# First full version of the fused WKV attention and Hadamard-ternary FFN kernel in raw Bass: five engine programs, hand-written semaphores and aliased on-chip buffers

A Trainium2 kernel in raw Bass, reviewed for correctness before it was run.

## The reference

~~~python
import numpy as np
import jax
import jax.numpy as jnp
def _softmax(x, axis=-1):
    return jax.nn.softmax(x, axis=axis)
def _gelu(x):
    return jax.nn.gelu(x, approximate=True)
def _silu(x):
    return jax.nn.silu(x)
def _sigmoid(x):
    return jax.nn.sigmoid(x)
def _layernorm(x, axis=-1, eps=1e-05):
    m = jnp.mean(x, axis=axis, keepdims=True)
    v = jnp.var(x, axis=axis, keepdims=True)
    return (x - m) / jnp.sqrt(v + eps)
def _scatter_add(tgt, idx, src, axis=0):
    return tgt.at[idx].add(src)
def _segment_sum(src, seg, n):
    return jax.ops.segment_sum(src, seg, n)
kernel_name = 'mk_xattn_ffn_d1_seqx_r2_6e91ce'
def setup_inputs(seed: int=0):
    np.random.seed(seed)
    _w = jnp.asarray
    def _rec_inputs():
        import jax
        import jax.numpy as jnp
        _rk = jax.random.key(seed)
        x = 0.000341 + 1 * jax.random.normal(jax.random.fold_in(_rk, 1), (8, 512, 1024), jnp.float32)
        _lenS = 512 - jax.random.randint(jax.random.fold_in(_rk, 7), (8,), 0, max(1, 512 // 4) + 1, jnp.int32)
        _lenS2 = 512 - jax.random.randint(jax.random.fold_in(_rk, 8), (8,), 0, max(1, 512 // 4) + 1, jnp.int32)
        _ctx_2048P = jax.random.normal(jax.random.fold_in(_rk, 11), (8, 16, 1024), jnp.float32)
        _ctx_2048c = jax.random.dirichlet(jax.random.fold_in(_rk, 511), 0.3 * jnp.ones((16,), jnp.float32), (8, 512))
        _ctx_2048t = jnp.einsum('bsk,bkd->bsd', _ctx_2048c, _ctx_2048P)
        _ctx_2048t = _ctx_2048t * jax.lax.rsqrt(jnp.mean(jnp.square(_ctx_2048t)) + 1e-12) * 0.953939
        ctx_2048 = -1.47943e-05 + 1.00017 * (_ctx_2048t + 0.3 * jax.random.normal(jax.random.fold_in(_rk, 611), (8, 512, 1024), jnp.float32))
        return (x, ctx_2048)
    x, ctx_2048 = _rec_inputs()
    def _L0_xattn_setup():
        import jax, jax.numpy as jnp
        import numpy as np
        def _wkv(time_decay, time_first, k, v):
            w = -jnp.exp(time_decay)
            u = time_first
            B, T, C = k.shape
            aa = jnp.zeros((B, C), dtype=k.dtype)
            bb = jnp.zeros((B, C), dtype=k.dtype)
            pp = jnp.full((B, C), -1e+38, dtype=k.dtype)
            def step(carry, kv_t):
                aa, bb, pp = carry
                kt, vt = kv_t
                ww = u + kt
                q = jnp.maximum(pp, ww)
                e1 = jnp.exp(pp - q)
                e2 = jnp.exp(ww - q)
                y_t = (e1 * aa + e2 * vt) / (e1 * bb + e2)
                ww2 = pp + w
                q2 = jnp.maximum(ww2, kt)
                e1b = jnp.exp(ww2 - q2)
                e2b = jnp.exp(kt - q2)
                new_carry = (e1b * aa + e2b * vt, e1b * bb + e2b, q2)
                return (new_carry, y_t)
            ks = jnp.transpose(k, (1, 0, 2))
            vs = jnp.transpose(v, (1, 0, 2))
            _, ys = jax.lax.scan(step, (aa, bb, pp), (ks, vs))
            return jnp.transpose(ys, (1, 0, 2))
        key = jax.random.key(seed)
        k1, k2, k3, k4 = jax.random.split(key, 4)
        B, T, C = (8, 512, 1024)
        return {'batch_size': B, 'seq_len': T, 'embedding_dim': C, 'time_decay': jax.random.normal(k1, (C,), dtype=jnp.float32), 'time_first': jax.random.normal(k2, (C,), dtype=jnp.float32), 'k': jax.random.normal(k3, (B, T, C), dtype=jnp.float32), 'v': jax.random.normal(k4, (B, T, C), dtype=jnp.float32)}
    _L0_xattn_all = _L0_xattn_setup()
    _L0_xattn_in = {k: v for k, v in _L0_xattn_all.items() if k in ('time_decay', 'time_first')}
    del _L0_xattn_all
    def _L0_ffn_setup():
        import jax, jax.numpy as jnp
        import numpy as np
        ACT_BITS = 8
        HIDDEN = 1024
        INTERMEDIATE = 2048
        EPS = 1e-05
        def fwht(x):
            shape = x.shape
            n = shape[-1]
            x = x.reshape(-1, n)
            h = 1
            while h < n:
                x = x.reshape(-1, n // (2 * h), 2, h)
                a, b = (x[:, :, 0, :], x[:, :, 1, :])
                x = jnp.stack((a + b, a - b), axis=2).reshape(-1, n)
                h *= 2
            return (x * (1.0 / np.sqrt(n))).reshape(shape)
        def _ste(x, q):
            return x + jax.lax.stop_gradient(q - x)
        def act_quant(x, bits):
            qb = float(2 ** (bits - 1) - 1)
            scale = qb / jnp.clip(jnp.max(jnp.abs(x), axis=-1, keepdims=True), EPS, None)
            q = jnp.clip(jnp.round(x * scale), -qb, qb) / scale
            return _ste(x, q)
        def weight_quant(w):
            scale = jnp.clip(jnp.mean(jnp.abs(w)), EPS, None)
            q = jnp.clip(jnp.round(w / scale), -1.0, 1.0) * scale
            return _ste(w, q)
        def hbitlinear(x, w, bits):
            xq = act_quant(fwht(x), bits)
            wq = weight_quant(w)
            return jnp.einsum('bsd,fd->bsf', xq, wq)
        key = jax.random.key(seed)
        k1, k2, k3 = jax.random.split(key, 3)
        hidden_states = jax.random.normal(k1, (4, 2048, HIDDEN), dtype=jnp.float32)
        w_up = jax.random.normal(k2, (INTERMEDIATE, HIDDEN), dtype=jnp.float32) * 0.02
        w_down = jax.random.normal(k3, (HIDDEN, INTERMEDIATE), dtype=jnp.float32) * 0.02
        return {'hidden_states': hidden_states, 'w_up': w_up, 'w_down': w_down}
    _L0_ffn_all = _L0_ffn_setup()
    _L0_ffn_in = {k: v for k, v in _L0_ffn_all.items() if k in ('w_up', 'w_down')}
    del _L0_ffn_all
    return {'x': x, 'ctx_2048': ctx_2048, 'L0_xattn_time_decay': _L0_xattn_in['time_decay'], 'L0_xattn_time_first': _L0_xattn_in['time_first'], 'L0_ffn_w_up': _L0_ffn_in['w_up'], 'L0_ffn_w_down': _L0_ffn_in['w_down']}
def reference(x, ctx_2048, L0_xattn_time_decay, L0_xattn_time_first, L0_ffn_w_up, L0_ffn_w_down):
    import jax
    import jax.numpy as jnp
    def _L0_xattn_ref(batch_size, seq_len, embedding_dim, time_decay, time_first, k, v):
        import jax, jax.numpy as jnp
        import numpy as np
        def _wkv(time_decay, time_first, k, v):
            w = -jnp.exp(time_decay)
            u = time_first
            B, T, C = k.shape
            aa = jnp.zeros((B, C), dtype=k.dtype)
            bb = jnp.zeros((B, C), dtype=k.dtype)
            pp = jnp.full((B, C), -1e+38, dtype=k.dtype)
            def step(carry, kv_t):
                aa, bb, pp = carry
                kt, vt = kv_t
                ww = u + kt
                q = jnp.maximum(pp, ww)
                e1 = jnp.exp(pp - q)
                e2 = jnp.exp(ww - q)
                y_t = (e1 * aa + e2 * vt) / (e1 * bb + e2)
                ww2 = pp + w
                q2 = jnp.maximum(ww2, kt)
                e1b = jnp.exp(ww2 - q2)
                e2b = jnp.exp(kt - q2)
                new_carry = (e1b * aa + e2b * vt, e1b * bb + e2b, q2)
                return (new_carry, y_t)
            ks = jnp.transpose(k, (1, 0, 2))
            vs = jnp.transpose(v, (1, 0, 2))
            _, ys = jax.lax.scan(step, (aa, bb, pp), (ks, vs))
            return jnp.transpose(ys, (1, 0, 2))
        assert seq_len <= 512
        return _wkv(time_decay, time_first, k, v)
    def _L0_ffn_ref(hidden_states, w_up, w_down):
        import jax, jax.numpy as jnp
        import numpy as np
        ACT_BITS = 8
        HIDDEN = 1024
        INTERMEDIATE = 2048
        EPS = 1e-05
        def fwht(x):
            shape = x.shape
            n = shape[-1]
            x = x.reshape(-1, n)
            h = 1
            while h < n:
                x = x.reshape(-1, n // (2 * h), 2, h)
                a, b = (x[:, :, 0, :], x[:, :, 1, :])
                x = jnp.stack((a + b, a - b), axis=2).reshape(-1, n)
                h *= 2
            return (x * (1.0 / np.sqrt(n))).reshape(shape)
        def _ste(x, q):
            return x + jax.lax.stop_gradient(q - x)
        def act_quant(x, bits):
            qb = float(2 ** (bits - 1) - 1)
            scale = qb / jnp.clip(jnp.max(jnp.abs(x), axis=-1, keepdims=True), EPS, None)
            q = jnp.clip(jnp.round(x * scale), -qb, qb) / scale
            return _ste(x, q)
        def weight_quant(w):
            scale = jnp.clip(jnp.mean(jnp.abs(w)), EPS, None)
            q = jnp.clip(jnp.round(w / scale), -1.0, 1.0) * scale
            return _ste(w, q)
        def hbitlinear(x, w, bits):
            xq = act_quant(fwht(x), bits)
            wq = weight_quant(w)
            return jnp.einsum('bsd,fd->bsf', xq, wq)
        h = hbitlinear(hidden_states, w_up, ACT_BITS)
        h = jnp.square(jax.nn.relu(h))
        return hbitlinear(h, w_down, ACT_BITS)
    x = x + _L0_xattn_ref(8, 512, 1024, L0_xattn_time_decay, L0_xattn_time_first, _layernorm(x, axis=-1), ctx_2048)
    x = x + _L0_ffn_ref(_layernorm(x, axis=-1), L0_ffn_w_up, L0_ffn_w_down)
    return x
_drawn_inputs = setup_inputs
def setup_inputs(seed=0):
    import zlib
    import numpy as np
    out = dict(_drawn_inputs(seed))
    spreads = {}
    factors = {}
    for name, (base, spread) in spreads.items():
        noise = np.random.default_rng([zlib.crc32(name.encode()), seed]).standard_normal(out[name].shape)
        drawn = base * np.exp(spread * noise) if base else spread * noise
        out[name] = jnp.asarray(drawn.astype(out[name].dtype))
    for name, factor in factors.items():
        out[name] = (out[name] * factor).astype(out[name].dtype)
    return out
~~~

## The kernel

A first version; none has passed the check yet.

The kernel runs the WKV recurrence for batch b+1 alongside the quantised FFN for batch b, in one software-pipelined loop over five engines. WKV becomes two hardware scans per channel block, with a Ln/Exp reciprocal refined by one Newton step. The Walsh-Hadamard transform is split into a 128-wide matmul, a DMA that deals channels across partitions, and a second small Hadamard matmul. Its DC coefficient is dropped in place of subtracting the layernorm mean, rounding uses a magic-number add, and the ternary weights stay resident in bf16.

~~~python
from contextlib import ExitStack
import numpy as np
import concourse.bass as bass
from concourse import mybir
F32 = mybir.dt.float32
BF16 = mybir.dt.bfloat16
ALU = mybir.AluOpType
ACT = mybir.ActivationFunctionType
AX_X = mybir.AxisListType.X
P = 128
EPS = 1e-5
QMAX = 127.0
MAGIC = 1.5 * 2.0**23
def ffn_wkv_program(nc, x, ctx, time_decay, time_first, w_up, w_down, h128, h16i8, h8i16, ident, out):
    B, T, C = x.shape
    F = w_up.shape[0]
    TT = T // P
    CC = C // P
    FC = F // P
    LX = P // CC
    LH = P // FC
    MX = P // LX
    MH = P // LH
    HALF = C // 2
    G2 = F // 512
    assert (T, TT, CC, FC, MX, MH) == (512, 4, 8, 16, 8, 16)
    es = ExitStack()
    with es:
        def sb(name, shape, dt=F32):
            return es.enter_context(nc.sbuf_tensor(name, shape, dt))
        def sem(name):
            return es.enter_context(nc.semaphore(name))
        bank = [es.enter_context(nc.psum_tensor(f"bank{i}", [P, 512], F32)) for i in range(6)]
        bank67 = es.enter_context(nc.psum_tensor("bank67", [P, 1024], F32))
        bank += [bank67[:, 0:512], bank67[:, 512:1024]]
        wupT = sb("wupT", [P, MX, F], BF16)
        wdnT = sb("wdnT", [P, MH, C], BF16)
        arena = sb("arena", [P, 24576])
        kb = arena[:, 0:4096].rearrange("p (t c) -> p t c", t=TT)
        x2row = arena[:, 4096:8192].rearrange("p (t c) -> p t c", t=TT)
        resid = arena[:, 8192:12288].rearrange("p (t c) -> p t c", t=TT)
        dealt_x = arena[:, 12288:16384].rearrange("p (m t) -> p m t", m=MX)
        dealt_h = arena[:, 16384:24576].rearrange("p (m t) -> p m t", m=MH)
        qxT = sb("qxT", [P, MX, T], BF16)
        xr = sb("xr", [P, 2, TT, P])
        vr = sb("vr", [P, 2, TT, P])
        front = sb("front", [P, 4096])
        e = front[:, 0:2048].rearrange("p (s a t) -> p s a t", s=2, a=2)
        nd = front[:, 2048:3072].rearrange("p (a t) -> p a t", a=2)
        q2 = front[:, 0:2048].rearrange("p (g n) -> p g n", g=G2)
        qx = front[:, 2048:3072].rearrange("p (g n) -> p g n", g=2)
        rec = front[:, 3072:3584]
        yT = front[:, 3584:4096]
        st = sb("st", [P, 2, T + 1])
        x2T = sb("x2T", [P, 2, T])
        zx = sb("zx", [P, 2, T])
        hbuf = sb("hbuf", [P, 4 * T])
        hr = hbuf[:, :].rearrange("p (s t) -> p s t", s=4)
        q2T = hbuf[:, :].bitcast(BF16).rearrange("p (s m t) -> p s m t", s=2, m=MH)
        zh = sb("zh", [P, 3, T])
        junk = zx
        H128 = sb("H128", [P, P])
        H16I8 = sb("H16I8", [P, P])
        H8I16 = sb("H8I16", [P, P])
        idf = sb("idf", [P, P])
        idb = sb("idb", [P, P], BF16)
        tdu = sb("tdu", [P, 2, CC])
        chan = sb("chan", [P, 6, CC])
        decay, negs, gain, esneg, upr = (chan[:, i, :] for i in range(5))
        stats = sb("stats", [P, TT, 2, 6])
        mv = sb("mv", [P, TT, 2])
        sm = sb("sm", [P, 24, TT])
        (lnv, r0, vpe, nra, rstd, nmr, axm, sqx, lnx, stdx, mxx, invx, sx, rx, vx, nrx, beta, e2,
         m2, inv2, s2, gam, amx2, alpha) = (sm[:, i, :] for i in range(24))
        a2p = sb("a2p", [P, G2])
        wsum = sb("wsum", [P, 2, 16])
        wsc = sb("wsc", [P, 2, 4])
        names = (
            "dve_passed pool_passed const_in ch_in negs_ready ch_step w_in w_abs w_tot w_scale w_cmp w_tern w_turn w_out idb_done "
            "kx_in bn_done k_stats k_ln k_nr k_done "
            "kT_done vT_done ek_ready ev_done scan_done nd_done ln_done rec_ready y0_done y_done yrow_done "
            "x2_done x2Tp_done x2T_ready zxp_done zx_ready copied "
            "up_done relu_ready sq_done lowh_done zh_ready "
            "g2_done amax2 s2_ready step2 gam_ready q2_ready q2Tp_done q2T_ready down_done out_done stored "
            "gx_done sumsq_done lnx_done std_ready stepx sx_ready qx_ready qxTp_done qxT_ready rx_ready beta_step"
        ).split()
        s = {n: sem(n) for n in names}
        v_in = [sem("v_in0"), sem("v_in1")]
        x_in = [sem("x_in0"), sem("x_in1")]
        dealx = [sem("dealx0"), sem("dealx1")]
        dealh = [sem("dealh0"), sem("dealh1"), sem("dealh2")]
        PER_H = [(FC - i + 2) // 3 for i in range(3)]
        hbm = {"x": x.rearrange("b (t p) c -> b p t c", p=P), "ctx": ctx.rearrange("b (t p) c -> b p t c", p=P),
               "out": out.rearrange("b (t p) c -> b p t c", p=P)}
        block = es.enter_context(nc.Block())
        def tern_tile(w, i):
            width = (C, F)[w]
            base = arena[:, 16384 + 1024 * (i % 2):16384 + 1024 * (i % 2) + width // 2]
            return base.bitcast(BF16)
        def cmp_tile(w, i):
            width = (C, F)[w]
            return arena[:, 18432 + 1024 * (i % 2):18432 + 1024 * (i % 2) + width // 2].bitcast(BF16)
        def iterations(eng, body):
            body(-1, True, False)
            with eng.Fori(0, B - 1) as b:
                body(b, True, True)
            body(B - 1, False, True)
        @block.sync
        def _(sp):
            for t, src in ((H128, h128), (H16I8, h16i8), (H8I16, h8i16), (idf, ident)):
                sp.dma_start(t[:, :], src).then_inc(s["const_in"], 16)
            with nc.allow_non_contiguous_dma("1024 channel constants, once"):
                sp.dma_start(tdu[:, 0, :], time_decay.rearrange("(i p) -> p i", p=P)).then_inc(s["ch_in"], 16)
                sp.dma_start(tdu[:, 1, :], time_first.rearrange("(i p) -> p i", p=P)).then_inc(s["ch_in"], 16)
            for w in range(2):
                src = (w_up, w_down)[w].rearrange("(n p) c -> n p c", p=P)
                n, width = src.shape[0], src.shape[2]
                if w == 1:
                    sp.wait_ge(s["w_tern"], 16)
                for i in range(0, n, 2):
                    sp.dma_start(arena[:, i * width:(i + 2) * width].rearrange("p (n c) -> p n c", n=2),
                                 src[i:i + 2].rearrange("n p c -> p n c")).then_inc(s["w_in"], 16)
            sp.wait_ge(s["w_tern"], 24)
            def load_rows(n):
                sp.dma_start(kb, hbm["x"][n]).then_inc(s["kx_in"], 16)
            def load_v(n, c):
                sp.dma_start(vr[:, c % 2], hbm["ctx"][n][:, :, c * P:(c + 1) * P]).then_inc(v_in[c % 2], 16)
            def load_x(n, c):
                sp.dma_start(xr[:, c % 2], hbm["x"][n][:, :, c * P:(c + 1) * P]).then_inc(x_in[c % 2], 16)
            def deal_x(f, c):
                sp.wait_ge(s["zx_ready"], CC * f + c + 1)
                sp.dma_start(dealt_x[c * LX:(c + 1) * LX],
                             zx[:, c % 2, :]).then_inc(dealx[c % 2], 16)
            def deal_h(b, j):
                sp.wait_ge(s["zh_ready"], FC * b + j + 1)
                sp.dma_start(dealt_h[j * LH:(j + 1) * LH],
                             zh[:, j % 3, :]).then_inc(dealh[j % 3], 16)
            load_rows(0)
            for c in range(2):
                load_v(0, c)
                load_x(0, c)
            def body(b, has_front, has_back):
                f = b + 1
                for c in range(CC):
                    if has_front and c + 2 < CC:
                        sp.wait_ge(s["vT_done"], CC * f + c + 1)
                        load_v(f, c + 2)
                    if has_back and c >= 1:
                        deal_h(b, 2 * c - 2)
                    if has_front and 1 <= c < CC - 1:
                        sp.wait_ge(s["x2_done"], CC * f + c)
                        load_x(f, c + 1)
                    if has_back and c >= 1:
                        deal_h(b, 2 * c - 1)
                    if has_front and c >= 2:
                        deal_x(f, c - 2)
                if has_front:
                    sp.wait_ge(s["kT_done"], CC * f + CC)
                    nxt = (b + 2) % B
                    load_rows(nxt)
                    sp.wait_ge(s["vT_done"], CC * f + CC)
                    load_v(nxt, 0)
                    load_v(nxt, 1)
                if has_back:
                    deal_h(b, FC - 2)
                    deal_h(b, FC - 1)
                if has_front:
                    deal_x(f, CC - 2)
                    deal_x(f, CC - 1)
                    sp.wait_ge(s["x2_done"], CC * f + CC)
                    load_x(nxt, 0)
                    load_x(nxt, 1)
                for t in range(TT):
                    if has_back:
                        sp.wait_ge(s["out_done"], 2 * TT * b + 2 * t + 2)
                        sp.dma_start(hbm["out"][b][:, t, :], resid[:, t, :]).then_inc(s["stored"], 16)
                    if has_front:
                        if has_back:
                            sp.wait_ge(s["stored"], 16 * (TT * b + t + 1))
                        sp.dma_start(resid[:, t, :], x2row[:, t, :]).then_inc(s["copied"], 16)
            iterations(sp, body)
            sp.wait_ge(s["stored"], 16 * TT * B)
            sp.wait_ge(s["kx_in"], 16 * (B + 1))
            for i in range(2):
                sp.wait_ge(v_in[i], 16 * (B * CC // 2 + 1))
                sp.wait_ge(x_in[i], 16 * (B * CC // 2 + 1))
        @block.tensor
        def _(pe):
            ones = x2T[:, 0, 0:P]
            for w in range(2):
                n = (FC, CC)[w]
                pe.wait_ge(s["w_abs"], (16, 24)[w] + 1)
                pe.matmul(bank[w][:, 0:16], ones, wsum[:, w, :], start=True, stop=True).then_inc(s["w_tot"], 1)
                if w == 0:
                    pe.wait_ge(s["idb_done"], 1)
                for i in range(n):
                    pe.wait_ge(s["w_tern"], 16 * w + i + 1)
                    groups = (MX, MH)[w] // 8
                    for g in range(groups):
                        t = (i * groups + g)
                        total = 16 * w + t
                        if total >= 2:
                            pe.wait_ge(s["w_out"], total - 1)
                        dst = bank[2 + total % 2][:, :].bitcast(BF16)
                        row = tern_tile(w, i)
                        view = row.rearrange("p (h l m) -> p m h l", h=(CC, FC)[w], m=(MX, MH)[w])
                        for m in range(8):
                            mm = pe.transpose(dst[:, m * P:(m + 1) * P], view[:, 8 * g + m], idb[:, :])
                        mm.then_inc(s["w_turn"], 1)
            def turn_kv(f, c):
                kbank, vbank = (2, 3) if c == 0 else (4, 5)
                if c == 0:
                    pe.wait_ge(s["k_done"], TT * f + TT)
                else:
                    pe.wait_ge(s["ek_ready"], CC * f + c)
                if c == 1:
                    pe.wait_ge(s["ev_done"], CC * f + 1)
                pe.wait_ge(v_in[c % 2], 16 * (CC // 2 * f + c // 2 + 1))
                for t in range(TT):
                    mm = pe.transpose(bank[kbank][:, t * P:(t + 1) * P], kb[:, t, c * P:(c + 1) * P], idf[:, :])
                mm.then_inc(s["kT_done"], 1)
                if c >= 1:
                    pe.wait_ge(s["ev_done"], CC * f + c)
                for t in range(TT):
                    mm = pe.transpose(bank[vbank][:, t * P:(t + 1) * P], vr[:, c % 2, t, :], idf[:, :])
                mm.then_inc(s["vT_done"], 1)
            def turn_y(f, c):
                pe.wait_ge(s["y_done"], CC * f + c + 1)
                if 2 <= c < CC - 1:
                    pe.wait_ge(s["zx_ready"], CC * f + c - 1)
                elif c == CC - 1:
                    pe.wait_ge(s["zx_ready"], CC * f + c - 1)
                for t in range(TT):
                    mm = pe.transpose(bank[6][:, t * P:(t + 1) * P], yT[:, t * P:(t + 1) * P], idf[:, :])
                mm.then_inc(s["yrow_done"], 1)
            def turn_x2(f, c):
                pe.wait_ge(s["x2_done"], CC * f + c + 1)
                if c >= 1:
                    pe.wait_ge(s["x2T_ready"], CC * f + c)
                for t in range(TT):
                    mm = pe.transpose(bank[7][:, t * P:(t + 1) * P], x2row[:, t, c * P:(c + 1) * P], idf[:, :])
                mm.then_inc(s["x2Tp_done"], 1)
            def low_x(f, c):
                where = 6 if c < CC - 2 else 4 + (c - (CC - 2))
                pe.wait_ge(s["x2T_ready"], CC * f + c + 1)
                pe.matmul(bank[where][:, :], H128[:, :], x2T[:, c % 2, :], start=True, stop=True)\
                    .then_inc(s["zxp_done"], 1)
            def up(b, j):
                if j == 0:
                    pe.wait_ge(s["qxT_ready"], 2 * TT * b + 2 * TT)
                if j >= 2:
                    pe.wait_ge(s["relu_ready"], FC * b + j - 1)
                for m in range(MX):
                    mm = pe.matmul(bank[j % 2][:, :], wupT[:, m, j * P:(j + 1) * P], qxT[:, m, :],
                                   start=(m == 0), stop=(m == MX - 1))
                mm.then_inc(s["up_done"], 1)
            def low_h(b, j):
                pe.wait_ge(s["sq_done"], FC * b + j + 1)
                if j >= 2:
                    pe.wait_ge(s["zh_ready"], FC * b + j - 1)
                pe.matmul(bank[2 + j % 2][:, :], H128[:, :], hr[:, j % 4, :], start=True, stop=True)\
                    .then_inc(s["lowh_done"], 1)
            def high_h(b, t):
                if t == 0:
                    for i in range(3):
                        pe.wait_ge(dealh[i], 16 * PER_H[i] * b + 16 * PER_H[i])
                for g in range(G2):
                    if t >= 1:
                        pe.wait_ge(s["q2_ready"], G2 * TT * b + G2 * (t - 1) + g + 1)
                    for m in range(4):
                        mm = pe.matmul(bank[g][:, m * P:(m + 1) * P],
                                       dealt_h[:, 4 * g + m, t * P:(t + 1) * P], H16I8[:, :],
                                       start=True, stop=True)
                    mm.then_inc(s["g2_done"], 1)
            def high_x(f, t):
                if t == 0:
                    for i in range(2):
                        pe.wait_ge(dealx[i], 8 * CC * f + 8 * CC)
                else:
                    pe.wait_ge(s["qx_ready"], 2 * TT * f + 2 * t)
                for m in range(MX):
                    mm = pe.matmul(bank67[:, m * P:(m + 1) * P], dealt_x[:, m, t * P:(t + 1) * P],
                                   H8I16[:, :], start=True, stop=True)
                mm.then_inc(s["gx_done"], 1)
            def turn_qx(f, b, t, h, has_back):
                pe.wait_ge(s["qx_ready"], 2 * TT * f + 2 * t + h + 1)
                if h == 0 and has_back:
                    pe.wait_ge(s["q2T_ready"], G2 * TT * b + G2 * t + G2)
                if h == 1 or t >= 1:
                    pe.wait_ge(s["qxT_ready"], 2 * TT * f + 2 * t + h)
                for m in range(4):
                    mm = pe.transpose(bank[5][:, m * P:(m + 1) * P], qx[:, h, m * P:(m + 1) * P], idf[:, :])
                mm.then_inc(s["qxTp_done"], 1)
            def turn_q2(b, f, t, g, has_front):
                pe.wait_ge(s["q2_ready"], G2 * TT * b + G2 * t + g + 1)
                if g >= 1 or t >= 1:
                    pe.wait_ge(s["q2T_ready"], G2 * TT * b + G2 * t + g)
                if g == 0 and t >= 1 and has_front:
                    pe.wait_ge(s["qxT_ready"], 2 * TT * f + 2 * t)
                for m in range(4):
                    mm = pe.transpose(bank[5][:, m * P:(m + 1) * P], q2[:, g, m * P:(m + 1) * P], idf[:, :])
                mm.then_inc(s["q2Tp_done"], 1)
            def down(b, t, h, m0, m1):
                if m0 == 0:
                    if h == 0:
                        pe.wait_ge(s["q2T_ready"], G2 * TT * b + G2 * t + G2)
                    if t >= 1 or h >= 1:
                        pe.wait_ge(s["out_done"], 2 * TT * b + 2 * t + h)
                for m in range(m0, m1):
                    mm = pe.matmul(bank[4][:, :], q2T[:, t % 2, m, :], wdnT[:, m, h * HALF:(h + 1) * HALF],
                                   start=(m == 0), stop=(m == MH - 1), skip_group_check=True)
                if m1 == MH:
                    mm.then_inc(s["down_done"], 1)
            pe.wait_ge(s["w_out"], 32)
            def body(b, has_front, has_back):
                f = b + 1
                if has_front:
                    turn_kv(f, 0)
                for c in range(CC):
                    if has_back:
                        up(b, 2 * c)
                    if has_front and c + 1 < CC:
                        turn_kv(f, c + 1)
                    if has_front and c >= 1:
                        turn_y(f, c - 1)
                    if has_back and c >= 1:
                        low_h(b, 2 * c - 2)
                    if has_back:
                        up(b, 2 * c + 1)
                    if has_front and c >= 1:
                        turn_x2(f, c - 1)
                    if has_back and c >= 1:
                        low_h(b, 2 * c - 1)
                    if has_front and c >= 2:
                        low_x(f, c - 2)
                if has_back:
                    low_h(b, FC - 2)
                if has_front:
                    turn_y(f, CC - 1)
                if has_back:
                    low_h(b, FC - 1)
                if has_front:
                    low_x(f, CC - 2)
                    turn_x2(f, CC - 1)
                    low_x(f, CC - 1)
                for t in range(TT):
                    if has_back:
                        high_h(b, t)
                    if has_front and t >= 1:
                        turn_qx(f, b, t - 1, 0, has_back)
                    if has_back and t >= 1:
                        down(b, t - 1, 0, 0, MH)
                    if has_front and t >= 1:
                        turn_qx(f, b, t - 1, 1, has_back)
                    if has_front:
                        high_x(f, t)
                    for g in range(G2):
                        if has_back:
                            turn_q2(b, f, t, g, has_front)
                            if t >= 1:
                                down(b, t - 1, 1, 4 * g, 4 * g + 4)
                if has_front:
                    turn_qx(f, b, TT - 1, 0, has_back)
                    turn_qx(f, b, TT - 1, 1, has_back)
                if has_back:
                    down(b, TT - 1, 0, 0, MH)
                    down(b, TT - 1, 1, 0, MH)
            iterations(pe, body)
        @block.scalar
        def _(act):
            for w in range(2):
                width = (C, F)[w]
                n = (FC, CC)[w]
                act.wait_ge(s["w_in"], (128, 192)[w])
                for i in range(1, n, 2):
                    scrap = front[:, (i // 2) * width // 2:(i // 2 + 1) * width // 2].bitcast(BF16)
                    act.activation(scrap, arena[:, i * width:(i + 1) * width], ACT.Abs,
                                   accum_out=wsum[:, w, i:i + 1]).then_inc(s["w_abs"], 1)
                groups = (MX, MH)[w] // 8
                for i in range(n):
                    for g in range(groups):
                        total = 16 * w + i * groups + g
                        act.wait_ge(s["w_turn"], total + 1)
                        src = bank[2 + total % 2][:, :].bitcast(BF16).rearrange("p (m l) -> p m l", m=8)
                        dst = (wupT, wdnT)[w][:, 8 * g:8 * g + 8, i * P:(i + 1) * P]
                        act.activation(dst, src, ACT.Copy).then_inc(s["w_out"], 1)
            act.wait_ge(s["ch_in"], 32)
            act.activation(decay, tdu[:, 0, :], ACT.Exp).then_inc(s["ch_step"], 1)
            act.wait_ge(s["ch_step"], 1)
            act.activation(decay, decay, ACT.Exp, scale=-1.0).then_inc(s["ch_step"], 1)
            act.wait_ge(s["negs_ready"], 1)
            act.activation(gain, upr, ACT.Exp).then_inc(s["ch_step"], 1)
            act.activation(esneg, negs, ACT.Exp).then_inc(s["ch_step"], 1)
            act.wait_ge(s["ch_step"], 4)
            def ln_rows(n):
                act.wait_ge(s["k_stats"], n + 1)
                act.activation(lnv, vpe, ACT.Ln).then_inc(s["k_ln"], 1)
                act.wait_ge(s["k_ln"], 2 * n + 1)
                act.activation(r0, lnv, ACT.Exp, scale=-0.5).then_inc(s["k_ln"], 1)
            def exp_k(f, c):
                act.wait_ge(s["kT_done"], CC * f + c + 1)
                if c >= 2:
                    act.wait_ge(s["nd_done"], CC * f + c - 1)
                act.activation(e[:, c % 2, 1, :], bank[2 if c == 0 else 4][:, :], ACT.Exp,
                               bias=negs[:, c:c + 1]).then_inc(s["ek_ready"], 1)
            def recip(f, c):
                act.wait_ge(s["nd_done"], CC * f + c + 1)
                if c >= 1:
                    act.wait_ge(s["y0_done"], CC * f + c)
                act.activation(rec, nd[:, 1, :], ACT.Ln, scale=esneg[:, c:c + 1]).then_inc(s["ln_done"], 1)
                act.wait_ge(s["ln_done"], CC * f + c + 1)
                act.activation(rec, rec, ACT.Exp, scale=-1.0, bias=negs[:, c:c + 1]).then_inc(s["rec_ready"], 1)
            def x2T_out(f, c):
                act.wait_ge(s["x2Tp_done"], CC * f + c + 1)
                if c >= 2:
                    act.wait_ge(s["zxp_done"], CC * f + c - 1)
                act.activation(x2T[:, c % 2, :], bank[7][:, :], ACT.Copy).then_inc(s["x2T_ready"], 1)
            def zx_out(f, c):
                act.wait_ge(s["zxp_done"], CC * f + c + 1)
                if c >= 2:
                    act.wait_ge(dealx[c % 2], 8 * CC * f + 16 * (c // 2))
                where = 6 if c < CC - 2 else 4 + (c - (CC - 2))
                act.activation(zx[:, c % 2, :], bank[where][:, :], ACT.Copy).then_inc(s["zx_ready"], 1)
            def relu(b, j):
                act.wait_ge(s["up_done"], FC * b + j + 1)
                if j >= 4:
                    act.wait_ge(s["lowh_done"], FC * b + j - 3)
                act.activation(hr[:, j % 4, :], bank[j % 2][:, :], ACT.Relu).then_inc(s["relu_ready"], 1)
            def zh_out(b, j):
                act.wait_ge(s["lowh_done"], FC * b + j + 1)
                if j >= 3:
                    act.wait_ge(dealh[j % 3], 16 * PER_H[j % 3] * b + 16 * (j // 3))
                act.activation(zh[:, j % 3, :], bank[2 + j % 2][:, :], ACT.Copy).then_inc(s["zh_ready"], 1)
            def quant_h(b, t):
                act.wait_ge(s["s2_ready"], TT * b + t + 1)
                for g in range(G2):
                    act.activation(q2[:, g, :], bank[g][:, :], ACT.Copy, scale=s2[:, t:t + 1], bias=MAGIC)\
                        .then_inc(s["q2_ready"], 1)
            def q2T_out(b, t, g):
                act.wait_ge(s["q2Tp_done"], G2 * TT * b + G2 * t + g + 1)
                if t >= 2 and g == 0:
                    act.wait_ge(s["down_done"], 2 * TT * b + 2 * (t - 1))
                act.activation(q2T[:, t % 2, 4 * g:4 * g + 4, :],
                               bank[5][:, :].rearrange("p (m t) -> p m t", m=4), ACT.Copy, bias=-MAGIC)\
                    .then_inc(s["q2T_ready"], 1)
            def sumsq_x(f, t):
                act.wait_ge(s["stepx"], 3 * (TT * f + t) + 1)
                act.activation(junk.rearrange("p a t -> p (a t)")[:, 1:C], bank67[:, 1:C], ACT.Square,
                               accum_out=sqx[:, t:t + 1]).then_inc(s["sumsq_done"], 1)
                act.wait_ge(s["sumsq_done"], TT * f + t + 1)
                act.activation(lnx[:, t:t + 1], sqx[:, t:t + 1], ACT.Ln, scale=1.0 / C**2, bias=EPS)\
                    .then_inc(s["lnx_done"], 1)
                act.wait_ge(s["lnx_done"], TT * f + t + 1)
                act.activation(stdx[:, t:t + 1], lnx[:, t:t + 1], ACT.Exp, scale=0.5).then_inc(s["std_ready"], 1)
            def quant_x(f, t):
                act.wait_ge(s["sx_ready"], TT * f + t + 1)
                act.activation(qx[:, 0, 0:1], bank[6][:, 0:1], ACT.Copy, scale=0.0, bias=MAGIC)
                act.activation(qx[:, 0, 1:512], bank[6][:, 1:512], ACT.Copy, scale=sx[:, t:t + 1], bias=MAGIC)\
                    .then_inc(s["qx_ready"], 1)
                act.activation(qx[:, 1, :], bank[7][:, :], ACT.Copy, scale=sx[:, t:t + 1], bias=MAGIC)\
                    .then_inc(s["qx_ready"], 1)
            ln_rows(0)
            def body(b, has_front, has_back):
                f = b + 1
                if has_front:
                    exp_k(f, 0)
                for c in range(CC):
                    if has_back:
                        relu(b, 2 * c)
                    if has_front and c + 1 < CC:
                        exp_k(f, c + 1)
                    if has_back and c >= 1:
                        zh_out(b, 2 * c - 2)
                    if has_back:
                        relu(b, 2 * c + 1)
                    if has_front:
                        recip(f, c)
                    if has_front and c >= 1:
                        x2T_out(f, c - 1)
                    if has_back and c >= 1:
                        zh_out(b, 2 * c - 1)
                    if has_front and c >= 2:
                        zx_out(f, c - 2)
                if has_back:
                    zh_out(b, FC - 2)
                    zh_out(b, FC - 1)
                if has_front:
                    zx_out(f, CC - 2)
                    x2T_out(f, CC - 1)
                    zx_out(f, CC - 1)
                    for i in range(2):
                        act.wait_ge(dealx[i], 8 * CC * f + 8 * CC)
                for t in range(TT):
                    if has_back:
                        quant_h(b, t)
                    if has_front:
                        sumsq_x(f, t)
                    if has_back:
                        q2T_out(b, t, 0)
                        q2T_out(b, t, 1)
                    if has_front:
                        quant_x(f, t)
                    if has_back:
                        q2T_out(b, t, 2)
                        q2T_out(b, t, 3)
                    if has_front and t == 1:
                        ln_rows(b + 2)
                if has_front:
                    act.activation(rx, lnx, ACT.Exp, scale=-0.5).then_inc(s["rx_ready"], 1)
            iterations(act, body)
        @block.vector
        def _(dve):
            dve.memset(x2T[:, 0, 0:P], 1.0).then_inc(s["w_abs"], 1)
            dve.memset(wsum[:, 1, CC:16], 0.0)
            dve.wait_ge(s["const_in"], 64)
            dve.tensor_copy(idb[:, :], idf[:, :]).then_inc(s["idb_done"], 1)
            dve.wait_ge(s["ch_in"], 32)
            dve.tensor_scalar(upr, tdu[:, 1, :], 87.0, None, ALU.min).then_inc(s["k_nr"], 1)
            dve.wait_ge(s["k_nr"], 1)
            dve.tensor_scalar(negs, upr, 0.0, -0.5, ALU.max, ALU.mult).then_inc(s["negs_ready"], 1)
            for w in range(2):
                width = (C, F)[w]
                n = (FC, CC)[w]
                dve.wait_ge(s["w_in"], (128, 192)[w])
                for i in range(0, n, 2):
                    dve.tensor_reduce(wsum[:, w, i:i + 1], arena[:, i * width:(i + 1) * width], AX_X, ALU.add,
                                      apply_absolute_value=True).then_inc(s["w_abs"], 1)
                dve.wait_ge(s["w_tot"], w + 1)
                scale, half, nhalf, per = (wsc[:, w, k:k + 1] for k in range(4))
                k = 4 * w
                dve.tensor_reduce(scale, bank[w][:, 0:16], AX_X, ALU.add).then_inc(s["w_scale"], 1)
                dve.wait_ge(s["w_scale"], k + 1)
                dve.tensor_scalar(scale, scale, 1.0 / (C * F), EPS, ALU.mult, ALU.max).then_inc(s["w_scale"], 1)
                dve.wait_ge(s["w_scale"], k + 2)
                dve.tensor_scalar(half, scale, 0.5, None, ALU.mult)
                dve.tensor_scalar(nhalf, scale, -0.5, None, ALU.mult).then_inc(s["w_scale"], 1)
                dve.tensor_scalar(per, scale, 1.0 / (QMAX * (32.0, 1.0)[w]), None, ALU.mult)\
                    .then_inc(s["w_scale"], 1)
                dve.wait_ge(s["w_scale"], k + 4)
                for i in range(n):
                    tile = arena[:, i * width:(i + 1) * width]
                    if i >= 2:
                        dve.wait_ge(s["w_turn"], 16 * w + (i - 1) * (1, 2)[w])
                    elif w == 1:
                        dve.wait_ge(s["w_turn"], 16)
                    dve.tensor_scalar(cmp_tile(w, i), tile, nhalf, None, ALU.is_lt).then_inc(s["w_cmp"], 1)
                    dve.wait_ge(s["w_cmp"], 16 * w + i + 1)
                    dve.scalar_tensor_tensor(out=tern_tile(w, i), in0=tile, scalar=half, in1=cmp_tile(w, i),
                                             op0=ALU.is_gt, op1=ALU.subtract).then_inc(s["w_tern"], 1)
            wdn_per = wsc[:, 1, 3:4]
            wup_per = wsc[:, 0, 3:4]
            def row_stats(n, lo, hi):
                if lo == 0:
                    dve.wait_ge(s["kx_in"], 16 * n + 16)
                for t in range(lo, hi):
                    for h in range(2):
                        dve.bn_stats(stats[:, t, h, :], kb[:, t, h * 512:(h + 1) * 512]).then_inc(s["bn_done"], 1)
                dve.wait_ge(s["bn_done"], 3 * TT * n + 3 * lo + 2 * (hi - lo))
                dve.sem_inc(s["dve_passed"], 1)
                for t in range(lo, hi):
                    dve.bn_aggr(mv[:, t, :], stats[:, t, :, :].rearrange("p h s -> p (h s)")).then_inc(s["bn_done"], 1)
            def row_var(n):
                dve.wait_ge(s["bn_done"], 3 * TT * n + 3 * TT)
                dve.tensor_scalar(vpe, mv[:, :, 1], EPS, None, ALU.add).then_inc(s["k_stats"], 1)
            def newton(r, v, tmp, dst, chain, base):
                dve.tensor_tensor(tmp, r, r, ALU.mult).then_inc(chain, 1)
                dve.wait_ge(chain, base + 1)
                dve.tensor_tensor(tmp, tmp, v, ALU.mult).then_inc(chain, 1)
                dve.wait_ge(chain, base + 2)
                dve.tensor_scalar(tmp, tmp, -0.5, 1.5, ALU.mult, ALU.add).then_inc(chain, 1)
                dve.wait_ge(chain, base + 3)
                dve.tensor_tensor(dst, r, tmp, ALU.mult).then_inc(chain, 1)
                dve.wait_ge(chain, base + 4)
            def row_scale(n):
                dve.wait_ge(s["k_ln"], 2 * n + 2)
                newton(r0, vpe, nra, rstd, s["k_nr"], 5 * n + 1)
                dve.scalar_tensor_tensor(out=nmr, in0=mv[:, :, 0], scalar=-1.0, in1=rstd, op0=ALU.mult,
                                         op1=ALU.mult).then_inc(s["k_nr"], 1)
            def add_y(f, c):
                dve.wait_ge(s["yrow_done"], CC * f + c + 1)
                dve.wait_ge(x_in[c % 2], 16 * (CC // 2 * f + c // 2 + 1))
                dve.tensor_tensor(x2row[:, :, c * P:(c + 1) * P], xr[:, c % 2, :, :],
                                  bank[6][:, :].rearrange("p (t c) -> p t c", t=TT), ALU.subtract)\
                    .then_inc(s["x2_done"], 1)
            def wkv(f, c):
                d = decay[:, c:c + 1].to_broadcast([P, T])
                slot = e[:, c % 2]
                dve.wait_ge(s["ek_ready"], CC * f + c + 1)
                dve.wait_ge(s["vT_done"], CC * f + c + 1)
                dve.tensor_tensor(slot[:, 0, :], slot[:, 1, :], bank[3 if c == 0 else 5][:, :], ALU.mult)\
                    .then_inc(s["ev_done"], 1)
                dve.tensor_tensor_scan(st[:, 1, 1:T + 1], d, slot[:, 1, :], 0.0, ALU.mult, ALU.add)\
                    .then_inc(s["scan_done"], 1)
                dve.wait_ge(s["ev_done"], CC * f + c + 1)
                dve.tensor_tensor_scan(st[:, 0, 1:T + 1], d, slot[:, 0, :], 0.0, ALU.mult, ALU.add)\
                    .then_inc(s["scan_done"], 1)
                dve.tensor_copy(st[:, :, 0:1], slot[:, :, 0:1]).then_inc(s["scan_done"], 1)
                dve.wait_ge(s["scan_done"], 3 * (CC * f + c + 1))
                dve.scalar_tensor_tensor(out=nd, in0=slot, scalar=gain[:, c:c + 1], in1=st[:, :, 0:T],
                                         op0=ALU.mult, op1=ALU.add).then_inc(s["nd_done"], 1)
                if c >= 1:
                    add_y(f, c - 1)
                dve.wait_ge(s["rec_ready"], CC * f + c + 1)
                dve.tensor_tensor(nd, nd, rec.unsqueeze(1).to_broadcast([P, 2, T]), ALU.mult)\
                    .then_inc(s["y0_done"], 1)
                dve.wait_ge(s["y0_done"], CC * f + c + 1)
                if c >= 1:
                    dve.wait_ge(s["yrow_done"], CC * f + c)
                dve.scalar_tensor_tensor(out=yT, in0=nd[:, 1, :], scalar=2.0, in1=nd[:, 0, :],
                                         op0=ALU.subtract, op1=ALU.mult).then_inc(s["y_done"], 1)
            def scale_h(b, t):
                for g in range(G2):
                    dve.wait_ge(s["g2_done"], G2 * TT * b + G2 * t + g + 1)
                    dve.tensor_reduce(a2p[:, g:g + 1], bank[g][:, :], AX_X, ALU.max, apply_absolute_value=True)\
                        .then_inc(s["amax2"], 1)
                col = slice(t, t + 1)
                n = 3 * (TT * b + t)
                dve.wait_ge(s["amax2"], G2 * TT * b + G2 * t + G2)
                dve.tensor_reduce(amx2[:, col], a2p[:, :], AX_X, ALU.max).then_inc(s["step2"], 1)
                dve.wait_ge(s["step2"], n + 1)
                dve.tensor_tensor(m2[:, col], amx2[:, col], e2[:, col], ALU.max).then_inc(s["step2"], 1)
                dve.wait_ge(s["step2"], n + 2)
                dve.reciprocal(inv2[:, col], m2[:, col]).then_inc(s["step2"], 1)
                dve.wait_ge(s["step2"], n + 3)
                dve.tensor_scalar(s2[:, col], inv2[:, col], QMAX, None, ALU.mult).then_inc(s["s2_ready"], 1)
                dve.scalar_tensor_tensor(out=gam[:, col], in0=m2[:, col], scalar=wdn_per, in1=beta[:, col],
                                         op0=ALU.mult, op1=ALU.mult).then_inc(s["gam_ready"], 1)
            def scale_x(f, t):
                col = slice(t, t + 1)
                n = 3 * (TT * f + t)
                dve.wait_ge(s["gx_done"], TT * f + t + 1)
                dve.tensor_reduce(axm[:, col], bank67[:, 1:C], AX_X, ALU.max, apply_absolute_value=True)\
                    .then_inc(s["stepx"], 1)
                dve.wait_ge(s["std_ready"], TT * f + t + 1)
                dve.wait_ge(s["stepx"], n + 1)
                dve.tensor_scalar(mxx[:, col], stdx[:, col], EPS * C**0.5, axm[:, col], ALU.mult, ALU.max)\
                    .then_inc(s["stepx"], 1)
                dve.wait_ge(s["stepx"], n + 2)
                dve.reciprocal(invx[:, col], mxx[:, col]).then_inc(s["stepx"], 1)
                dve.wait_ge(s["stepx"], n + 3)
                dve.tensor_scalar(sx[:, col], invx[:, col], QMAX, None, ALU.mult).then_inc(s["sx_ready"], 1)
            def qxT_out(f, t, h):
                dve.wait_ge(s["qxTp_done"], 2 * TT * f + 2 * t + h + 1)
                dve.tensor_scalar(qxT[:, 4 * h:4 * h + 4, t * P:(t + 1) * P],
                                  bank[5][:, :].rearrange("p (m t) -> p m t", m=4), -MAGIC, None, ALU.add)\
                    .then_inc(s["qxT_ready"], 1)
            def residual(b, t, h):
                if t == 0 and h == 0:
                    dve.wait_ge(s["copied"], 16 * TT * b + 16 * TT)
                if h == 0:
                    dve.wait_ge(s["gam_ready"], TT * b + t + 1)
                dve.wait_ge(s["down_done"], 2 * TT * b + 2 * t + h + 1)
                half = resid[:, t, h * HALF:(h + 1) * HALF]
                dve.scalar_tensor_tensor(out=half, in0=bank[4][:, :], scalar=gam[:, t:t + 1], in1=half,
                                         op0=ALU.mult, op1=ALU.add).then_inc(s["out_done"], 1)
            def token_scales(f):
                dve.wait_ge(s["rx_ready"], f + 1)
                n = 10 * f
                ch = s["beta_step"]
                dve.tensor_scalar(vx, sqx, 1.0 / C**2, EPS, ALU.mult, ALU.add).then_inc(ch, 1)
                dve.wait_ge(ch, n + 1)
                newton(rx, vx, nrx, vx, ch, n + 1)
                dve.scalar_tensor_tensor(out=alpha, in0=mxx, scalar=wup_per, in1=vx, op0=ALU.mult,
                                         op1=ALU.mult).then_inc(ch, 1)
                dve.wait_ge(ch, n + 6)
                dve.tensor_tensor(beta, alpha, alpha, ALU.mult).then_inc(ch, 1)
                dve.wait_ge(ch, n + 7)
                dve.tensor_scalar(beta, beta, F**-0.5, None, ALU.mult).then_inc(ch, 1)
                dve.wait_ge(ch, n + 8)
                dve.reciprocal(e2, beta).then_inc(ch, 1)
                dve.wait_ge(ch, n + 9)
                dve.tensor_scalar(e2, e2, EPS, None, ALU.mult).then_inc(ch, 1)
                dve.wait_ge(ch, n + 10)
            dve.wait_ge(s["ch_step"], 4)
            row_stats(0, 0, TT)
            row_var(0)
            row_scale(0)
            def body(b, has_front, has_back):
                f = b + 1
                if has_front:
                    for c in range(CC):
                        if c == 0:
                            if not isinstance(f, int) or f >= 1:
                                dve.wait_ge(s["copied"], 16 * TT * f)
                        wkv(f, c)
                    add_y(f, CC - 1)
                for t in range(TT):
                    if has_back:
                        scale_h(b, t)
                    if has_front and t >= 1:
                        qxT_out(f, t - 1, 0)
                    if has_back and t >= 1:
                        residual(b, t - 1, 0)
                    if has_front and t >= 1:
                        qxT_out(f, t - 1, 1)
                    if has_front:
                        scale_x(f, t)
                        if t == 0:
                            row_stats(b + 2, 0, 2)
                        if t == 1:
                            row_stats(b + 2, 2, 4)
                            row_var(b + 2)
                        if t == 2:
                            row_scale(b + 2)
                    if has_back and t >= 1:
                        residual(b, t - 1, 1)
                if has_front:
                    qxT_out(f, TT - 1, 0)
                    qxT_out(f, TT - 1, 1)
                if has_back:
                    residual(b, TT - 1, 0)
                    residual(b, TT - 1, 1)
                if has_front:
                    token_scales(f)
            iterations(dve, body)
        @block.gpsimd
        def _(pool):
            def normalise(n):
                pool.wait_ge(s["k_nr"], 5 * n + 6)
                pool.sem_inc(s["pool_passed"], 1)
                for t in range(TT):
                    pool.tensor_scalar(kb[:, t, :], kb[:, t, :], rstd[:, t:t + 1], nmr[:, t:t + 1],
                                       ALU.mult, ALU.add).then_inc(s["k_done"], 1)
            normalise(0)
            def body(b, has_front, has_back):
                if has_back:
                    for j in range(FC):
                        pool.wait_ge(s["relu_ready"], FC * b + j + 1)
                        pool.tensor_tensor(hr[:, j % 4, :], hr[:, j % 4, :], hr[:, j % 4, :], ALU.mult)\
                            .then_inc(s["sq_done"], 1)
                if has_front:
                    normalise(b + 2)
            iterations(pool, body)
_INS = ["x", "ctx_2048", "L0_xattn_time_decay", "L0_xattn_time_first", "L0_ffn_w_up", "L0_ffn_w_down"]
def _hadamard(n):
    h = np.ones((1, 1), np.float32)
    while h.shape[0] < n:
        h = np.block([[h, h], [h, -h]])
    return h
def kernel(**inputs):
    import numpy as _np
    import concourse.bacc as _bacc
    from concourse import mybir as _mybir
    from concourse.bass_utils import run_bass_kernel_spmd as _run
    nc = _bacc.Bacc("TRN2", target_bir_lowering=False, num_devices=1, dynamic_dma_scratch_size=1024)
    arrays = {n: _np.ascontiguousarray(inputs[n]) for n in _INS}
    arrays["h128"] = _hadamard(128)
    arrays["h16i8"] = _np.kron(_hadamard(16), _np.eye(8, dtype=_np.float32))
    arrays["h8i16"] = _np.kron(_hadamard(8), _np.eye(16, dtype=_np.float32))
    arrays["ident"] = _np.eye(128, dtype=_np.float32)
    args = [nc.dram_tensor(n + "_dram", a.shape, _mybir.dt.from_np(a.dtype), kind="ExternalInput").ap()
            for n, a in arrays.items()]
    shape = arrays["x"].shape
    args.append(nc.dram_tensor("out_dram", shape, _mybir.dt.float32, kind="ExternalOutput").ap())
    ffn_wkv_program(nc, *args)
    r = _run(nc, [{n + "_dram": a for n, a in arrays.items()}], core_ids=[0])
    return r.results[0]["out_dram"]
~~~

## The check

The check is the build for the chip, then a run in the instruction-level simulator with its race detector on. The run must end, and the outputs must be finite and agree with the reference within bounds. The ways it can end:

A. it passes
B. a data race: two accesses to the same memory (SBUF, PSUM or DRAM) that nothing orders, a PSUM bank conflict among them
C. a semaphore race: a wait that different increments can meet, or an increment or clear that is not ordered with a wait and can change what the wait sees
D. deadlock or hang: instructions wait on each other for ever, whether the build finds the cycle, the simulator stops, or the run times out
E. NaN or inf turns up in an output or on the way
F. wrong values: finite, but they differ from the reference by more than the check allows
G. a read of memory that was never written or still holds another tile's data, or an access out of bounds
H. the build refuses the kernel: no space, an operand or instruction that the hardware rules do not allow, or a check of the builder such as low-precision accumulation
I. the chip stops the program with an error

## The review, before the run

**PSUM, the riskiest area.**
- Bank 6 alternates `turn_y` and `low_x`. Before `low_x(f,c)` overwrites y of block c+1, `turn_x2(f,c+1)` has waited for `x2_done`. Before `turn_y(f,c)` overwrites z of block c-2, it waits for `zx_ready >= CC*f + c - 1`. Safe.
- Banks 4 and 5 pass from the last `residual`/`qxT_out` to `turn_kv(f,1)`. That call waits for `ev_done >= CC*f+1`, which DVE signals after those reads.
- Banks 2 and 3 pass from k/v block 0 to `low_h`. The `ek_ready` and `ev_done` waits in `turn_kv(f,1)` come first.
- Bank 67: `sumsq_x` waits for the DVE reduce through `stepx`, and `high_x(t)` waits for `qx_ready` 2t. ACT and DVE never read it together.
- Bank 5 in the quantising phase: `turn_qx` and `turn_q2` wait for each other's evacuations.
- The split `down` group accumulates alone in bank 4 while transposes go to bank 5, so no start flag clears its written bits.

**Aliased SBUF.**
- `e`/`nd` share `front` with `q2`/`qx`. `exp_k` waits for `kT_done`, which PE signals after the last `turn_q2` and `turn_qx`.
- `q2T` over `hr`: `relu` waits for `up_done`, behind every `down`. For t >= 2, `q2T_out` waits for `down_done >= 2*TT*b + 2*(t-1)`.
- `junk` over `zx`: ACT first waits for both `dealx` totals.
- `x2row` and `resid`: DVE waits for `copied >= 16*TT*f`, and SP waits for `stored` before each refill.

**Counts.**
- `bn_done` rises 12 per batch. The split waits are 12n+4 and 12n+10, which match.
- `k_nr` starts at 1 and gains 5 per batch; Pool waits for 5n+6.
- - `beta_step` gains 10 per batch and `stepx` 3 per token block; both match.
- `PER_H` is 6, 5, 5, and `dealx` gains 64 per parity per batch.
- `w_abs` reaches 17 and then 25.
- `v_in` and `x_in` end at 16·33, including the dummy prefetch.
- DMAs sharing a semaphore are waited for only by their total, or one is in flight at a time.

**Same-engine read after write.** The Newton chains, the scans, `gam`, `a2p`, `rec` and `lnx` each have a wait. `nd` is covered through ACT's `rec_ready`.

**Deadlock.** Following PE, ACT, DVE, Pool and SP at trips c and t, each wait points to an earlier trip or an earlier instruction. SP prefetches rows before any wait of the quantising phase.

**Layout.** The deal maps l = l'·8+m (x) or l'·16+m (h). The weight view `(h l m)` and the `kron` matrices use the same order. Column 0 is DC, excluded by `1:C` and quantised to zero.

**Numerics.**
- The variance is sumsq/C², and the clamp is `EPS * C**0.5` times std.
- `gam` = m2·scale/127·beta, with beta = alpha²/√F.
- The integers are exact in bf16, and the products sum below 2^24.
- `st[:, :, 0]` copied from the first element gives num/den = v at t=0, as the reference does.
- `yT` is negated and `add_y` subtracts it.

**Space.** The tensors total about 221.3 KiB per partition. The Trainium skill's SBUF page gives 224 KiB active, and the kernel cuts the DMA scratch to 1 KiB, so it fits narrowly. About 74 semaphores are used.

**Uninitialised reads.** `wsum[:, 1, CC:16]` is zeroed, and every other column is written before it is read.

**Least trust: what the builder accepts.** `ACT.Ln, scale=1.0 / C**2, bias=EPS` is the only non-Copy activation with a nonzero float bias. The skill's ScalarE page allows immediates, but the builder may want a registered constant. The deal DMA pairs a [16,8,512] destination with a [128,512] source. `(b + 2) % B` must lower on a loop register. The weight transposes take a three-dimensional strided operand. None of these is plainly illegal. Second is the race detector's view of long transitive orderings, which all close on paper.

Chances: A 54%, B 10%, C 4%, D 4%, E 3%, F 7%, G 3%, H 14%, I 1%.

Forecast: A.

## The result

The version passed the check.

## Why

The pass is a single run; no earlier try or run with a part left out is shown. What follows is read from the code. The "slips" are not run.

**Bank 6 at the end of the channel loop.** PE issues `turn_y(f, CC - 1)`, then `low_x(f, CC - 2)`, and only then `turn_x2(f, CC - 1)`, which waits for `x2_done`. At `low_x(f, CC - 2)` DVE may not yet have read y of block 7 from bank 6. The line `where = 6 if c < CC - 2 else 4 + (c - (CC - 2))` sends the last two blocks to banks 4 and 5. Their k and v readers are finished, because `y_done` of block 7 follows them. Writing bank 6 there could overwrite y unread.

**`qx` over `nd`, one buffer for all token tiles.** `quant_x(f, t)` has no direct wait on the transposes of tile t-1. The order comes through program order on two engines. On PE both `turn_qx(f, b, t - 1, ...)` calls stand before `high_x(f, t)`, whose `gx_done` leads DVE to `sx_ready`, on which ACT waits. On DVE `qxT_out(f, t - 1, 1)`, which waits for `qxTp_done`, stands before `scale_x(f, t)`, which signals `sx_ready`. In the first trip, where `has_back` is false, moving `high_x` above the second `turn_qx` would leave only the DVE link.

**`q2T` over `hr`.** Both take 8 KiB per partition. ACT's first write follows `q2Tp_done`, which PE signals after every `low_h`. A slot is reused at t >= 2 behind `down_done >= 2*TT*b + 2*(t - 1)`, so both halves of tile t-2 are finished.

**DMA semaphores.** `zx_out` for c >= 2 waits for `8 * CC * f + 16 * (c // 2)`, the full count of earlier deals of that parity. The next deal on that semaphore waits for `zx_ready`, so two deals never share it in flight. `dealh` works likewise, with 6, 5 and 5 transfers per batch. A `zh` ring of two slots, with the old waits, could overwrite a slot whose deal is still in flight.

**Deadlock.** In the first quantising trip DVE runs `row_stats(b + 2, 0, 2)`, which waits for `kx_in`. SP issues `load_rows(nxt)` after its channel-loop waits and `kT_done`, ahead of its `out_done` waits. Placed after SP's store loop, SP would wait for outputs that DVE could not reach.

**Counts.** Per batch `bn_done` rises by 12, `k_nr` by 5 after a start of 1, and `beta_step` by 10. The waits use the same bases. `v_in` and `x_in` end at 16·33 with the dummy prefetch of `(b + 2) % B`.

**PSUM accumulation.** `high_h`, `high_x` and the transposes put several outputs into one bank but accumulate nothing. The split `down` group has bank 4 to itself while transposes use bank 5.

**Numerics.** The Sylvester transform splits as H8 or H16 times H128. The deal, the `kron` matrices and the weight view `(h l m)` agree on channel order. Column 0 is the mean term; it is left out of `1:C` and quantised to zero. Then sumsq/C² is the variance. Integers up to 127 and ternary weights are exact in bf16, and the sums stay below 2^24. The Newton step `(den·rec - 2)·(num·rec)` gives -y, and `add_y` subtracts it.

**Build.** The tensors take about 221.3 KiB, plus 1 KiB of scratch if `dynamic_dma_scratch_size` is bytes per partition. The pass shows that the builder took this, the float bias on `Ln`, the strided transposes and the modulo on the loop variable.

The evidence does not settle how close the outputs came to the bounds. It also does not show which waits are redundant, or why `dve_passed` and `pool_passed` are incremented although nothing waits on them.

## On a chip

The pass leaves open the numbers a chip gives: the Trainium skill's "ScalarE: Activation LUTs" page reports a measured error of up to 165 ULP for `Exp` on [1, 2), and the WKV Newton step corrects only the reciprocal, not `e` itself. A changed last bit before a magic-number rounding can move a quantised value by one step. Whether the simulator models the tables is not shown, and neither speed nor a chip run is shown.

## The review in hindsight

The forecast was right. The deciding step was walking each shared bank and aliased buffer to the wait that frees it, for instance bank 6 through `turn_x2` and banks 4 and 5 through `ev_done >= CC*f+1`, together with counts that agree (12 for `bn_done`, 5 for `k_nr`, 16·33 for the prefetch). Its space estimate of 221.3 KiB is borne out by adding up the tensors.

Three places were thinner than the rest. Deadlock was closed with "each wait points to an earlier trip or an earlier instruction", which states the conclusion; only SP's row prefetch was given as a reason. The bank 6 entry did not mention that `low_x(f, CC - 2)` runs before `turn_x2(f, CC - 1)`, where its stated rule would not hold. The move to banks 4 and 5 is what keeps that place safe. The handover of `qx` from tile to tile, which rests on the program order of PE and DVE, was also not worked out.

The builder risks it trusted least, such as `ACT.Ln, scale=1.0 / C**2, bias=EPS`, were accepted. The code alone could not have settled that, so keeping 14% on a refusal was fair.

## What to carry to other kernels

When a buffer or bank has no direct wait between its last reader and its next writer, find the chain through the other engines and name each program-order link in it; a reordering of those calls can break it unless a second chain gives the same order, so look for that too. In a software-pipelined loop, check the last trips separately, since a rule that frees a bank in the middle of the loop may not hold at its end. For several DMAs on one semaphore, show that only one is in flight or that the wait asks for the full total of every DMA issued on it so far; the Trainium skill's "DMA: Bandwidth & Descriptors" page warns that two in flight can fill a smaller count together.
